# Slot-lookup stage of the expert-choice FFN: per-expert handshakes between the one-hot matmuls, the index arithmetic and the gathers

A Trainium2 kernel in raw Bass, reviewed for correctness before it was run.

## The reference

~~~python
import numpy as np
import jax
import jax.numpy as jnp
def _softmax(x, axis=-1):
    return jax.nn.softmax(x, axis=axis)
def _gelu(x):
    return jax.nn.gelu(x, approximate=True)
def _silu(x):
    return jax.nn.silu(x)
def _sigmoid(x):
    return jax.nn.sigmoid(x)
def _layernorm(x, axis=-1, eps=1e-05):
    m = jnp.mean(x, axis=axis, keepdims=True)
    v = jnp.var(x, axis=axis, keepdims=True)
    return (x - m) / jnp.sqrt(v + eps)
def _scatter_add(tgt, idx, src, axis=0):
    return tgt.at[idx].add(src)
def _segment_sum(src, seg, n):
    return jax.ops.segment_sum(src, seg, n)
kernel_name = 'mk_metaformer_d1_conv_nchw512_r4_369be5'
def setup_inputs(seed: int=0):
    np.random.seed(seed)
    _w = jnp.asarray
    def _rec_inputs():
        import jax
        import jax.numpy as jnp
        _gk = jax.random.key(seed)
        x = -0.000125 + 0.9999 * jax.random.normal(jax.random.fold_in(_gk, 1), (16, 128, 16, 16), jnp.float32)
        return x
    x = _rec_inputs()
    def _L0_conv_setup():
        import jax, jax.numpy as jnp
        import numpy as np
        EPS = 1e-08
        def _compute_W(V, C, eps=EPS):
            W = jnp.eye(C, dtype=V.dtype)
            def step(W, v):
                v = v / (jnp.linalg.norm(v) + eps)
                W = W - 2.0 * jnp.outer(v, v @ W)
                return (W, None)
            W, _ = jax.lax.scan(step, W, V)
            return W
        key = jax.random.key(seed)
        k1, k2 = jax.random.split(key)
        x = jax.random.normal(k1, (16, 128, 16, 16), dtype=jnp.float32)
        V = jax.random.normal(k2, (32, 128), dtype=jnp.float32)
        return {'x': x, 'V': V}
    _L0_conv_all = _L0_conv_setup()
    _L0_conv_in = {k: v for k, v in _L0_conv_all.items() if k in ('V',)}
    del _L0_conv_all
    def _L0_ffn_setup():
        import jax, jax.numpy as jnp
        import numpy as np
        NUM_EXPERTS = 32
        GROUP_SIZE = 4
        NUM_GROUPS = NUM_EXPERTS // GROUP_SIZE
        C_CAP = 1.0
        key = jax.random.key(seed)
        ks = jax.random.split(key, 5)
        B, S, H = (16, 512, 128)
        D_FF = int(H * 4 * (2.0 / 3.0))
        x = jax.random.normal(ks[0], (B, S, H), dtype=jnp.float32)
        W_router = jax.random.normal(ks[1], (H, NUM_EXPERTS), dtype=jnp.float32) * (1.0 / np.sqrt(H))
        b_router = jnp.zeros((NUM_EXPERTS,), dtype=jnp.float32)
        W_up = jax.random.normal(ks[2], (NUM_GROUPS, H, D_FF), dtype=jnp.float32) * (1.0 / np.sqrt(H))
        b_up = jnp.zeros((NUM_GROUPS, D_FF), dtype=jnp.float32)
        W_down = jax.random.normal(ks[3], (NUM_EXPERTS, D_FF, H), dtype=jnp.float32) * (1.0 / np.sqrt(D_FF))
        b_down = jnp.zeros((NUM_EXPERTS, H), dtype=jnp.float32)
        return {'x': x, 'W_router': W_router, 'b_router': b_router, 'W_up': W_up, 'b_up': b_up, 'W_down': W_down, 'b_down': b_down}
    _L0_ffn_all = _L0_ffn_setup()
    _L0_ffn_in = {k: v for k, v in _L0_ffn_all.items() if k in ('W_router', 'b_router', 'W_up', 'b_up', 'W_down', 'b_down')}
    del _L0_ffn_all
    return {'x': x, 'L0_conv_V': _L0_conv_in['V'], 'L0_ffn_W_router': _L0_ffn_in['W_router'], 'L0_ffn_b_router': _L0_ffn_in['b_router'], 'L0_ffn_W_up': _L0_ffn_in['W_up'], 'L0_ffn_b_up': _L0_ffn_in['b_up'], 'L0_ffn_W_down': _L0_ffn_in['W_down'], 'L0_ffn_b_down': _L0_ffn_in['b_down']}
def reference(x, L0_conv_V, L0_ffn_W_router, L0_ffn_b_router, L0_ffn_W_up, L0_ffn_b_up, L0_ffn_W_down, L0_ffn_b_down):
    import jax
    import jax.numpy as jnp
    def _L0_conv_ref(x, V):
        import jax, jax.numpy as jnp
        import numpy as np
        EPS = 1e-08
        def _compute_W(V, C, eps=EPS):
            W = jnp.eye(C, dtype=V.dtype)
            def step(W, v):
                v = v / (jnp.linalg.norm(v) + eps)
                W = W - 2.0 * jnp.outer(v, v @ W)
                return (W, None)
            W, _ = jax.lax.scan(step, W, V)
            return W
        B, C, H, Wd = x.shape
        W = _compute_W(V, C)
        return jnp.einsum('oc,bchw->bohw', W, x)
    def _L0_ffn_ref(x, W_router, b_router, W_up, b_up, W_down, b_down):
        import jax, jax.numpy as jnp
        import numpy as np
        NUM_EXPERTS = 32
        GROUP_SIZE = 4
        NUM_GROUPS = NUM_EXPERTS // GROUP_SIZE
        C_CAP = 1.0
        B, S, H = x.shape
        bs = B * S
        E = NUM_EXPERTS
        k = min(int(bs * C_CAP) // E, bs)
        xf = x.reshape(bs, H)
        h = xf @ W_router + b_router
        Sm = jax.nn.softmax(h, axis=-1)
        G_ek, idx_ek = jax.lax.top_k(Sm.T, k)
        tokens = xf[idx_ek]
        D_FF = W_up.shape[-1]
        tok_g = tokens.reshape(NUM_GROUPS, GROUP_SIZE, k, H)
        up = jnp.einsum('gjkh,ghf->gjkf', tok_g, W_up) + b_up[:, None, None, :]
        act = jax.nn.silu(up).reshape(E, k, D_FF)
        Eout = jnp.einsum('ekf,efh->ekh', act, W_down) + b_down[:, None, :]
        weighted = G_ek[..., None] * Eout
        y = jnp.zeros((bs, H), dtype=x.dtype).at[idx_ek.reshape(-1)].add(weighted.reshape(-1, H))
        return y.reshape(B, S, H)
    def _gn(v, G=32, eps=1e-05):
        B_, C_, H_, W_ = v.shape
        g = v.reshape(B_, G, C_ // G, H_, W_)
        m = jnp.mean(g, axis=(2, 3, 4), keepdims=True)
        s = jnp.var(g, axis=(2, 3, 4), keepdims=True)
        return ((g - m) / jnp.sqrt(s + eps)).reshape(v.shape)
    def _ln_c(v, eps=1e-06):
        m = jnp.mean(v, axis=1, keepdims=True)
        s = jnp.var(v, axis=1, keepdims=True)
        return (v - m) / jnp.sqrt(s + eps)
    def _ln_t(v, eps=1e-05):
        m = jnp.mean(v, axis=-1, keepdims=True)
        s = jnp.var(v, axis=-1, keepdims=True)
        return (v - m) / jnp.sqrt(s + eps)
    def _to_tokens(v):
        B_, C_, H_, W_ = v.shape
        return v.reshape(B_, C_, H_ * W_).transpose(0, 2, 1)
    def _from_tokens(t, like):
        B_, C_, H_, W_ = like.shape
        return t.transpose(0, 2, 1).reshape(B_, C_, H_, W_)
    x = x + _L0_conv_ref(_ln_c(x), L0_conv_V)
    t = _to_tokens(x)
    t = t + _L0_ffn_ref(_ln_t(t), L0_ffn_W_router, L0_ffn_b_router, L0_ffn_W_up, L0_ffn_b_up, L0_ffn_W_down, L0_ffn_b_down)
    x = _from_tokens(t, x)
    return x
_drawn_inputs = setup_inputs
def setup_inputs(seed=0):
    import zlib
    import numpy as np
    out = dict(_drawn_inputs(seed))
    spreads = {'L0_ffn_b_router': (0.0, 0.8), 'L0_ffn_b_up': (0.0, 0.8), 'L0_ffn_b_down': (0.0, 0.765)}
    factors = {}
    for name, (base, spread) in spreads.items():
        noise = np.random.default_rng([zlib.crc32(name.encode()), seed]).standard_normal(out[name].shape)
        drawn = base * np.exp(spread * noise) if base else spread * noise
        out[name] = jnp.asarray(drawn.astype(out[name].dtype))
    for name, factor in factors.items():
        out[name] = (out[name] * factor).astype(out[name].dtype)
    return out
~~~

## The kernel before

This version failed with a data race:

~~~text
PsumBankConflict: PSUM bank conflict (core 0): DVE READ(PZ) and the earlier PE WRITE(PZ) both use PSUM bank 0, partitions 0-31, and nothing orders them: the earlier instruction is PE instruction #152 and engine DVE is only synchronized with PE instructions through #151. Two engines may not access one 2048-byte PSUM bank within the same 32-partition quadrant at the same time, reads included and whether or not their bytes overlap (here partitions 0-127 on PE and 0-127 on DVE): the bank is one single-ported RAM per partition and the hardware does not arbitrate. On trn2 the NEFF runs to completion and NRT reports TRAINIUM_NC_ERROR_TYPE_PSUM_COLLISION (NRT_EXEC_COMPLETED_WITH_ERR, code 1004), a colliding read can return corrupted data and a colliding Activation or DVE write is mostly dropped; measured for every pairing of a PE write, an Activation read or write and a DVE read or write in one block, clean across quadrants and across banks. Order the two with a semaphore wait, or put them on different banks. (neuron-cc's scheduler fences such pairs, in a pass concourse does not run; Tile serializes the accesses to each PSUM bank.)
Prior Instruction I-1614 :  PE Matmult wait:S[onehot_ready]>=2 out=[dt.float32@PZ_set+256:[[2048, 128], [1, 129]]] in=[dt.bfloat16@cum_set+130:[[1040, 32], [1, 129]], dt.bfloat16@onehot_set+128:[[1024, 32], [1, 128]]] start_tensor_calc=True stop_tensor_calc=True tile_size=(32, 128) tile_position=(0, 0) 
[cut]
~~~

~~~python
import numpy as np
from contextlib import ExitStack
import concourse.bass as bass
from concourse import mybir
IMAGES, C, SIDE = 16, 128, 16
PIX = SIDE * SIDE
TOK = IMAGES * PIX
E = 32
K = TOK // E
GROUPS = 8
PER = E // GROUPS
DFF = 341
HH = 32
P = 128
CH = TOK // 512
TPC = 4
TILES = TOK // P
ROW = C + E
FF = [(0, 128), (128, 128), (256, DFF - 256)]
FR = DFF - 256
LEVELS = 5
FLOOR = 2.0 ** -102
EXP_ROUNDS = 7
MAN_ROUNDS = 23
C32 = {}
_at = 0
for _n, _w in [("ident", P), ("centre", P), ("two_eye", HH), ("merge", LEVELS * HH), ("tile_start", 1), ("slot_col", 1)]:
    C32[_n] = (_at, _at + _w)
    _at += _w
C32_COLS = _at
C16 = {}
_at = 0
for _n, _w in [("ident", P), ("tri", P), ("slots", P), ("keep", CH * P)]:
    C16[_n] = (_at, _at + _w)
    _at += _w
C16_COLS = _at
CH16 = {"same_expert": (0, P), "earlier_u": (P, 2 * P), "earlier_tile": (2 * P, 3 * P)}
CH16_COLS = 3 * P
def constants():
    from ml_dtypes import bfloat16
    i = np.arange(P)
    a = np.zeros((P, C32_COLS), np.float32)
    a[:, slice(*C32["ident"])] = np.eye(P)
    a[:, slice(*C32["centre"])] = np.eye(P) - 1.0 / P
    a[:HH, slice(*C32["two_eye"])] = 2 * np.eye(HH)
    r = np.arange(HH)
    for l in range(LEVELS):
        m = (r[:, None] >> (l + 1) == r[None, :] >> (l + 1)) & ((r[:, None] >> l & 1) == 0) & ((r[None, :] >> l & 1) == 1)
        a[:HH, C32["merge"][0] + l * HH:C32["merge"][0] + (l + 1) * HH] = m.T
    a[:, C32["tile_start"][0]] = (i % TILES) * P
    a[:, C32["slot_col"][0]] = i
    b = np.zeros((P, C16_COLS), np.float32)
    b[:, slice(*C16["ident"])] = np.eye(P)
    b[:, slice(*C16["tri"])] = i[:, None] <= i[None, :]
    b[:, slice(*C16["slots"])] = i[None, :]
    b[:, slice(*C16["keep"])] = (np.arange(CH * P) % P != 0)[None, :]
    h = np.zeros((P, CH16_COLS), np.float16)
    u, e = i // E, i % E
    h[:, 0:P] = e[:, None] == e[None, :]
    h[:, P:2 * P] = (e[:, None] == e[None, :]) & (u[:, None] < u[None, :])
    q, t = i // TILES, i % TILES
    h[:, 2 * P:] = (q[:, None] == q[None, :]) & (t[:, None] < t[None, :])
    return a, b.astype(bfloat16), h
def metaformer_block(nc, x, V, w_router, b_router, w_up, b_up, w_down, b_down, c32, c16, ch16, out):
    f32, bf16, f16, i32 = mybir.dt.float32, mybir.dt.bfloat16, mybir.dt.float16, mybir.dt.int32
    ALU, ACT, AX = mybir.AluOpType, mybir.ActivationFunctionType, mybir.AxisListType
    rows = nc.dram_tensor("token_rows", (TOK, ROW), f32, kind="Internal").ap()
    acc = [nc.dram_tensor(f"acc{i}", (TOK, C), f32, kind="Internal").ap() for i in range(2)]
    ctx = ExitStack()
    with ctx:
        def sb(name, shape, dt=f32):
            return ctx.enter_context(nc.sbuf_tensor(name, shape, dt))
        def pb(name, shape, dt=f32):
            return ctx.enter_context(nc.psum_tensor(name, shape, dt))
        def sem(name):
            return ctx.enter_context(nc.semaphore(name))
        k32 = sb("k32", [P, C32_COLS])
        k16 = sb("k16", [P, C16_COLS], bf16)
        kh16 = sb("kh16", [P, CH16_COLS], f16)
        def c_(name, n=P):
            return k32[0:n, slice(*C32[name])]
        ident, centre = c_("ident"), c_("centre")
        ident16 = k16[:, slice(*C16["ident"])]
        tri16 = k16[:, slice(*C16["tri"])]
        slots16 = k16[:, slice(*C16["slots"])]
        keep16 = k16[:, slice(*C16["keep"])]
        same_expert = kh16[:, 0:P]
        earlier_u = kh16[:, P:2 * P]
        earlier_tile = kh16[:, 2 * P:3 * P]
        X = sb("X", [P, CH, 512])
        v_raw = sb("v_raw", [HH, C])
        v_n = sb("v_n", [HH, C])
        v_sq = sb("v_sq", [HH, C])
        v_norm = sb("v_norm", [HH, 2])
        v_t = sb("v_t", [P, HH])
        gm = sb("gm", [HH, LEVELS, HH])
        Tm = sb("Tm", [HH, HH])
        Tt = sb("Tt", [HH, HH])
        Am = sb("Am", [HH, HH])
        b1 = sb("b1", [HH, C])
        b2 = sb("b2", [HH, C])
        wT = sb("wT", [P, P])
        wM = sb("wM", [P, P])
        router = sb("router", [P, E])
        router_b = sb("router_b", [P, E])
        wb = sb("wb", [P, E])
        stage_w = sb("stage_w", [P, C + 2 * E])
        bn1 = sb("bn1", [P, 2, TPC, 6])
        mv1 = sb("mv1", [P, 2, TPC, 2])
        rs1 = sb("rs1", [P, CH, TPC])
        ve1 = sb("ve1", [P, 2, TPC])
        bn2 = sb("bn2", [P, 2, TPC, 6])
        mv2 = sb("mv2", [P, 2, TPC, 2])
        rs2 = sb("rs2", [P, CH, TPC])
        nb2 = sb("nb2", [P, CH, TPC])
        ve2 = sb("ve2", [P, 2, TPC])
        mhalf = sb("mhalf", [P, TPC])
        xT = sb("xT", [P, 2, TPC, C])
        x1 = sb("x1", [P, TILES, C])
        xf = sb("xf", [P, TILES, C])
        lg = sb("lg", [P, 2, TPC, E])
        mx = sb("mx", [P, 2, TPC])
        pr = sb("pr", [P, 2, TPC, E])
        sm = sb("sm", [P, 2, TPC])
        rsm = sb("rsm", [P, 2, TPC])
        S = sb("S", [P, TILES, E])
        key = sb("key", [P, CH, P])
        junk = sb("junk", [P, CH * P], bf16)
        cand = sb("cand", [P, 1])
        step = sb("step", [P, 1])
        hit = sb("hit", [P, 1])
        cnt = sb("cnt", [P, 1], f16)
        gt = sb("gt", [P, CH * P], bf16)
        eq = sb("eq", [P, CH * P], bf16)
        rank = sb("rank", [P, CH, P], bf16)
        tie_tot = sb("tie_tot", [P, CH], f16)
        tie_inc = sb("tie_inc", [P, CH], f16)
        tie_exc = sb("tie_exc", [P, CH], f16)
        one8 = sb("one8", [P, CH])
        lim = sb("lim", [P, CH])
        tie_ok = sb("tie_ok", [P, CH, P], bf16)
        sel = sb("sel", [P, CH * P], bf16)
        selT = sb("selT", [P, E, TILES], bf16)
        tot = sb("tot", [P, GROUPS], f16)
        base = sb("base", [P, GROUPS])
        bend = sb("bend", [P, GROUPS])
        cum = sb("cum", [P, GROUPS, P + 2], bf16)
        after = sb("after", [P, GROUPS, P], bf16)
        onehot = sb("onehot", [P, GROUPS, P], bf16)
        junk2 = sb("junk2", [P, P], bf16)
        below = sb("below", [P, E])
        idx = sb("idx", [P, E], i32)
        wup = sb("wup", [P, GROUPS, DFF])
        bup = sb("bup", [P, 3, GROUPS])
        wdn = sb("wdn", [P, E, 2, C])
        wdn2 = sb("wdn2", [FR + 1, E, C])
        xg = sb("xg", [P, E, ROW])
        xgT = sb("xgT", [P, 2, 512])
        act = sb("act", [P, 2, 3, 512])
        eo = X[:, :, :].rearrange("p g (q c) -> p (g q) c", c=C)
        zero = sb("zero", [P, 1024])
        y0, y1, ysum, yo = x1, xf, x1, X
        PZ = pb("PZ", [P, 4, 512])
        PT = pb("PT", [P, 2, 512])
        PM = pb("PM", [P, 2, 512])
        s_const = sem("constants_loaded")
        s_v = sem("v_loaded")
        s_router = sem("router_loaded")
        s_x = [sem(f"x_loaded{g}") for g in range(CH)]
        s_wup = sem("w_up_loaded")
        s_wdn = sem("w_down_loaded")
        s_bup = sem("b_up_loaded")
        s_zero = sem("zero_ready")
        s_set = sem("w_setup_pe")
        s_setv = sem("w_setup_dve")
        s_seta = sem("w_setup_act")
        s_fill = sem("fills_ready")
        s_wst = sem("stage_w_ready")
        dch = sem("dve_chain")
        ach = sem("act_chain")
        pch = sem("pool_chain")
        s_xt = sem("x_transposed")
        s_xts = sem("x_transposed_in_sbuf")
        s_z = sem("mixed_ready")
        s_st1 = sem("channel_stats_ready")
        s_rs1 = sem("channel_rstd_ready")
        s_x1 = sem("residual_ready")
        s_st2 = sem("token_stats_ready")
        s_rs2 = sem("token_rstd_ready")
        s_xf = sem("normalised_ready")
        s_zfree = sem("mixed_used")
        s_lg = sem("logits_ready")
        s_exp = sem("exp_ready")
        s_S = sem("softmax_ready")
        s_sT = sem("softmax_transposed")
        s_key = sem("keys_ready")
        s_rows_x = sem("rows_x_stored")
        s_rows_s = sem("rows_s_stored")
        s_acc0 = sem("acc0_filled")
        s_acc1 = sem("acc1_filled")
        s_cnt = sem("counts_ready")
        s_sum = sem("count_sums_ready")
        s_tie = sem("tie_totals_ready")
        s_tieb = sem("tie_bases_ready")
        s_sel = sem("selection_ready")
        s_selp = sem("selection_transposed")
        s_selT = sem("selection_transposed_in_sbuf")
        s_cum = sem("prefix_counts_ready")
        s_tot = sem("tile_totals_ready")
        s_base = sem("tile_bases_ready")
        s_oh = sem("onehot_ready")
        s_find = sem("slot_rows_ready")
        s_idx = sem("indices_ready")
        s_g = [sem(f"gathered{g}") for g in range(GROUPS)]
        s_gT = sem("gathered_transposed")
        s_gTs = sem("gathered_transposed_in_sbuf")
        s_up = sem("up_ready")
        s_act = sem("activated")
        s_dn = sem("down_ready")
        s_eo = sem("expert_out_ready")
        s_sc = [sem(f"scattered{i}") for i in range(2)]
        s_y = [sem(f"y_loaded{g}") for g in range(CH)]
        s_ys = sem("y_summed")
        s_yT = sem("y_transposed")
        s_yo = sem("y_out_ready")
        s_out = sem("out_stored")
        block = ctx.enter_context(nc.Block())
        x_v = x.rearrange("(g b) c n -> g c b n", b=2)
        out_v = out.rearrange("(g b) c n -> g c b n", b=2)
        rows_v = rows.rearrange("(g u p) c -> g p u c", u=TPC, p=P)
        acc_v = [a.rearrange("(g u p) c -> g p u c", u=TPC, p=P) for a in acc]
        def per_chunk(t, g):
            return t[:, g * TPC:(g + 1) * TPC, :]
        @block.sync
        def _(sp):
            sp.dma_start(v_raw[:, :], V).then_inc(s_v, 16)
            sp.dma_start(k32[:, :], c32).then_inc(s_const, 16)
            for g in range(CH):
                sp.dma_start(X[:, g, :].rearrange("p (b n) -> p b n", b=2), x_v[g]).then_inc(s_x[g], 16)
                if g == 0:
                    sp.dma_start(k16[:, :], c16).then_inc(s_const, 16)
                    sp.dma_start(kh16[:, :], ch16).then_inc(s_const, 16)
            sp.dma_start(wup[:, :, :], w_up.rearrange("g c f -> c g f")).then_inc(s_wup, 16)
            for j, (f0, fn) in enumerate(FF):
                sp.dma_start(bup[0:fn, j, :], b_up[f0:f0 + fn, :]).then_inc(s_bup, 16)
            for j in range(2):
                sp.dma_start(wdn[:, :, j, :], w_down[:, j * P:(j + 1) * P, :].rearrange("e f c -> f e c")).then_inc(s_wdn, 16)
            sp.dma_start(wdn2[0:FR, :, :], w_down[:, 2 * P:DFF, :].rearrange("e f c -> f e c")).then_inc(s_wdn, 16)
            sp.dma_start(wdn2[FR:FR + 1, :, :], b_down.rearrange("(o e) c -> o e c", o=1)).then_inc(s_wdn, 16)
            sp.wait_ge(s_zero, 1)
            for q in range(4):
                sp.dma_start(acc[1][q * 1024:(q + 1) * 1024, :].rearrange("(p k) c -> p (k c)", p=P), zero[:, :]).then_inc(s_acc1, 16)
            for g in range(CH):
                sp.wait_ge(s_xf, TPC * (g + 1))
                sp.dma_start(rows_v[g, :, :, 0:C], per_chunk(xf, g)).then_inc(s_rows_x, 16)
            for i in range(2):
                sp.wait_ge(s_sc[i], 16 * (E // 2))
            for g in range(CH):
                sp.dma_start(per_chunk(y0, g), acc_v[0][g]).then_inc(s_y[g], 16)
                if g == 0:
                    sp.wait_ge(s_rows_x, 16 * CH)
                sp.dma_start(per_chunk(y1, g), acc_v[1][g]).then_inc(s_y[g], 16)
            for g in range(CH):
                sp.wait_ge(s_yo, g + 1)
                sp.dma_start(out_v[g], yo[:, g, :].rearrange("p (b n) -> p b n", b=2)).then_inc(s_out, 16)
            sp.wait_ge(s_out, 16 * CH)
        @block.gpsimd
        def _(pool):
            nch = [0]
            def link(ins):
                nch[0] += 1
                ins.then_inc(pch, 1)
                pool.wait_ge(pch, nch[0])
            nc.gpsimd.memset(zero[:, :], 0.0).then_inc(s_zero, 1)
            nc.gpsimd.memset(one8[:, :], 1.0).then_inc(s_fill, 1)
            nc.gpsimd.memset(act[:, :, :, :], 1.0).then_inc(s_fill, 1)
            link(nc.gpsimd.memset(mhalf[:, :], -0.5))
            for g in range(CH + 1):
                if g < CH:
                    pool.wait_ge(s_st1, g + 1)
                    link(nc.gpsimd.tensor_scalar(ve1[:, g % 2, :], mv1[:, g % 2, :, 1], 1e-6, None, ALU.add))
                    nc.gpsimd.tensor_tensor(rs1[:, g, :], ve1[:, g % 2, :], mhalf[:, :], ALU.pow).then_inc(s_rs1, 1)
                if g >= 1:
                    h = g - 1
                    pool.wait_ge(s_st2, h + 1)
                    link(nc.gpsimd.tensor_scalar(ve2[:, h % 2, :], mv2[:, h % 2, :, 1], 1e-5, None, ALU.add))
                    link(nc.gpsimd.tensor_tensor(rs2[:, h, :], ve2[:, h % 2, :], mhalf[:, :], ALU.pow))
                    link(nc.gpsimd.tensor_tensor(nb2[:, h, :], mv2[:, h % 2, :, 0], rs2[:, h, :], ALU.mult))
                    nc.gpsimd.tensor_scalar(nb2[:, h, :], nb2[:, h, :], -1.0, None, ALU.mult).then_inc(s_rs2, 1)
            for g in range(CH):
                pool.wait_ge(s_x1, TPC * (g + 1))
                pool.dma_start(acc_v[0][g], per_chunk(x1, g)).then_inc(s_acc0, 16)
            for g in range(CH):
                pool.wait_ge(s_S, g + 1)
                pool.dma_start(rows_v[g, :, :, C:ROW], per_chunk(S, g)).then_inc(s_rows_s, 16)
            def gather(g):
                pool.wait_ge(s_idx, g + 1)
                for e in range(g * PER, (g + 1) * PER):
                    nc.gpsimd.indirect_dma_start(
                        out=xg[:, e, :], out_offset=None, in_=rows[:, :],
                        in_offset=bass.IndirectOffsetOnAxis(ap=idx[:, e:e + 1], axis=0)).then_inc(s_g[g], 16)
            def scatter(g):
                for e in range(g * PER, (g + 1) * PER):
                    pool.wait_ge(s_eo, e + 1)
                    if e >= 2:
                        pool.wait_ge(s_sc[e % 2], 16 * (e // 2))
                    nc.gpsimd.indirect_dma_start(
                        out=acc[e % 2][:, :], out_offset=bass.IndirectOffsetOnAxis(ap=idx[:, e:e + 1], axis=0),
                        in_=eo[:, e, :], in_offset=None, compute_op=ALU.add).then_inc(s_sc[e % 2], 16)
            pool.wait_ge(s_rows_x, 16 * CH)
            pool.wait_ge(s_rows_s, 16 * CH)
            gather(0)
            gather(1)
            pool.wait_ge(s_acc0, 16 * CH)
            pool.wait_ge(s_acc1, 16 * 4)
            for g in range(GROUPS):
                if g + 2 < GROUPS:
                    gather(g + 2)
                scatter(g)
        @block.scalar
        def _(a):
            nch = [0]
            def link(ins):
                nch[0] += 1
                ins.then_inc(ach, 1)
                a.wait_ge(ach, nch[0])
            a.dma_start(router[:, :], w_router).then_inc(s_router, 16)
            a.dma_start(router_b[:, :], b_router.rearrange("(o e) -> o e", o=1).to_broadcast([P, E])).then_inc(s_router, 16)
            a.wait_ge(s_v, 16)
            link(nc.scalar.activation(v_sq[:, :], v_raw[:, :], ACT.Square, accum_out=v_norm[:, 0:1]))
            nc.scalar.activation(v_norm[:, 1:2], v_norm[:, 0:1], ACT.Sqrt).then_inc(s_seta, 1)
            def normalise(g):
                a.wait_ge(s_rs2, g + 1)
                for u in range(TPC):
                    nc.scalar.activation(xf[:, g * TPC + u, :], x1[:, g * TPC + u, :], ACT.Identity,
                                         bias=nb2[:, g, u:u + 1], scale=rs2[:, g, u:u + 1]).then_inc(s_xf, 1)
            def exps(g):
                a.wait_ge(s_lg, g + 1)
                if g >= 2:
                    a.wait_ge(s_S, g - 1)
                nc.scalar.activation(pr[:, g % 2, :, :], lg[:, g % 2, :, :], ACT.Exp).then_inc(s_exp, 1)
            def copy_x(g):
                a.wait_ge(s_xt, g + 1)
                if g >= 2:
                    a.wait_ge(s_x1, TPC * (g - 1))
                nc.scalar.activation(xT[:, g % 2, :, :], PT[:, g % 2, :].rearrange("p (u c) -> p u c", u=TPC), ACT.Copy).then_inc(s_xts, 1)
            for g in range(CH + 2):
                if g < CH:
                    copy_x(g)
                if 1 <= g <= CH:
                    normalise(g - 1)
                if g >= 2:
                    exps(g - 2)
            for g in range(GROUPS):
                a.wait_ge(s_gT, g + 1)
                if g >= 2:
                    a.wait_ge(s_up, 3 * (g - 1))
                nc.scalar.activation(xgT[:, g % 2, :], PT[:, 0, :], ACT.Copy).then_inc(s_gTs, 1)
                if g == 0:
                    a.wait_ge(s_bup, 48)
                    a.wait_ge(s_fill, 2)
                for j, (f0, fn) in enumerate(FF):
                    a.wait_ge(s_up, 3 * g + j + 1)
                    if g >= 2 and j == 0:
                        a.wait_ge(s_dn, PER * (g - 1))
                    src = PT[0:fn, 1, :] if (3 * g + j) % 2 == 0 else PM[0:fn, 0, :]
                    nc.scalar.activation(act[0:fn, g % 2, j, :], src, ACT.Silu, bias=bup[0:fn, j, g:g + 1]).then_inc(s_act, 1)
            for g in range(CH):
                a.wait_ge(s_yT, g + 1)
                nc.scalar.activation(yo[:, g, :], PT[:, g % 2, :], ACT.Copy).then_inc(s_yo, 1)
        @block.vector
        def _(v):
            nch = [0]
            def link(ins):
                nch[0] += 1
                ins.then_inc(dch, 1)
                v.wait_ge(dch, nch[0])
            v.wait_ge(s_seta, 1)
            link(nc.vector.tensor_scalar(v_norm[:, 1:2], v_norm[:, 1:2], 1e-8, None, ALU.add))
            link(nc.vector.reciprocal(v_norm[:, 0:1], v_norm[:, 1:2]))
            nc.vector.tensor_scalar(v_n[:, :], v_raw[:, :], v_norm[:, 0:1], None, ALU.mult).then_inc(s_setv, 1)
            v.wait_ge(s_set, 1)
            nc.vector.tensor_copy(v_t[:, :], PM[:, 0, 0:HH]).then_inc(s_setv, 1)
            v.wait_ge(s_const, 48)
            nc.vector.tensor_copy(Tm[:, :], c_("two_eye", HH))
            nc.vector.tensor_copy(Tt[:, :], c_("two_eye", HH))
            v.wait_ge(s_set, 2)
            nc.vector.tensor_tensor(gm[:, :, :], PM[0:HH, 1, 0:HH].unsqueeze(1).to_broadcast([HH, LEVELS, HH]),
                                    c_("merge", HH).rearrange("p (l h) -> p l h", l=LEVELS), ALU.mult).then_inc(s_setv, 1)
            for l in range(LEVELS):
                v.wait_ge(s_set, 3 + 2 * l)
                nc.vector.tensor_copy(Am[:, :], PM[0:HH, 0, 0:HH]).then_inc(s_setv, 1)
                v.wait_ge(s_set, 4 + 2 * l)
                nc.vector.tensor_tensor(Tm[:, :], Tm[:, :], PM[0:HH, 1, 0:HH], ALU.subtract)
                nc.vector.tensor_tensor(Tt[:, :], Tt[:, :], PM[0:HH, 1, HH:2 * HH], ALU.subtract).then_inc(s_setv, 1)
            n = 2 + 2 * LEVELS
            v.wait_ge(s_set, n + 1)
            nc.vector.tensor_copy(b1[:, :], PM[0:HH, 0, 0:C])
            nc.vector.tensor_copy(b2[:, :], PM[0:HH, 0, C:2 * C]).then_inc(s_setv, 1)
            v.wait_ge(s_set, n + 2)
            nc.vector.tensor_tensor(wT[:, :], ident, PM[:, 1, 0:C], ALU.subtract)
            nc.vector.tensor_tensor(wM[:, :], ident, PM[:, 1, C:2 * C], ALU.subtract)
            nc.vector.tensor_copy(stage_w[:, C + E:C + 2 * E], PM[:, 1, 2 * C:2 * C + E]).then_inc(s_setv, 1)
            v.wait_ge(s_set, n + 3)
            nc.vector.tensor_copy(stage_w[:, 0:C], PM[:, 0, 0:C])
            nc.vector.tensor_copy(wb[:, :], PM[:, 0, C:C + E]).then_inc(s_setv, 1)
            v.wait_ge(s_set, n + 4)
            nc.vector.tensor_copy(stage_w[:, C:C + E], PM[:, 1, 0:E]).then_inc(s_wst, 1)
            def stats1(g):
                v.wait_ge(s_xts, g + 1)
                for u in range(TPC):
                    ins = nc.vector.bn_stats(bn1[:, g % 2, u, :], xT[:, g % 2, u, :])
                link(ins)
                if g >= 2:
                    v.wait_ge(s_rs1, g - 1)
                for u in range(TPC):
                    ins = nc.vector.bn_aggr(mv1[:, g % 2, u, :], bn1[:, g % 2, u, :])
                ins.then_inc(s_st1, 1)
            def zview(g, lo, n):
                return PZ[:, 2 * (g % 2):2 * (g % 2) + 2, 0:2 * (C + 2 * E)].rearrange("p k (w c) -> p k w c", w=2)[:, :, :, lo:lo + n]
            def residual(g):
                v.wait_ge(s_z, g + 1)
                v.wait_ge(s_rs1, g + 1)
                for u in range(TPC):
                    z = PZ[:, 2 * (g % 2) + u // 2, (u % 2) * (C + 2 * E):(u % 2) * (C + 2 * E) + C]
                    nc.vector.scalar_tensor_tensor(x1[:, g * TPC + u, :], z, rs1[:, g, u:u + 1], xT[:, g % 2, u, :],
                                                   ALU.mult, ALU.add).then_inc(s_x1, 1)
                v.wait_ge(s_x1, TPC * (g + 1))
                for u in range(TPC):
                    ins = nc.vector.bn_stats(bn2[:, g % 2, u, :], x1[:, g * TPC + u, :])
                link(ins)
                if g >= 2:
                    v.wait_ge(s_rs2, g - 1)
                for u in range(TPC):
                    ins = nc.vector.bn_aggr(mv2[:, g % 2, u, :], bn2[:, g % 2, u, :])
                ins.then_inc(s_st2, 1)
            def b4(t):
                return t.unsqueeze(2).to_broadcast([P, TPC, E])
            def b22(t):
                return t.rearrange("p (k w) -> p k w", k=2).unsqueeze(3).to_broadcast([P, 2, 2, E])
            def logits(g):
                L = lg[:, g % 2, :, :]
                L22 = L.rearrange("p (k w) e -> p k w e", k=2)
                link(nc.vector.tensor_tensor(L22, zview(g, C, E), b22(rs1[:, g, :]), ALU.mult))
                ins = nc.vector.tensor_tensor(L22, L22, zview(g, C + E, E), ALU.add)
                ins.then_inc(s_zfree, 1)
                v.wait_ge(s_zfree, g + 1)
                v.wait_ge(s_rs2, g + 1)
                link(nc.vector.tensor_tensor(L, L, b4(rs2[:, g, :]), ALU.mult))
                link(nc.vector.tensor_tensor(L, L, router_b[:, :].unsqueeze(1).to_broadcast([P, TPC, E]), ALU.add))
                link(nc.vector.tensor_reduce(mx[:, g % 2, :], L, AX.X, ALU.max))
                nc.vector.tensor_tensor(L, L, b4(mx[:, g % 2, :]), ALU.subtract).then_inc(s_lg, 1)
            def softmax(g):
                v.wait_ge(s_exp, g + 1)
                link(nc.vector.tensor_reduce(sm[:, g % 2, :], pr[:, g % 2, :, :], AX.X, ALU.add))
                link(nc.vector.reciprocal(rsm[:, g % 2, :], sm[:, g % 2, :]))
                nc.vector.tensor_tensor(per_chunk(S, g), pr[:, g % 2, :, :], b4(rsm[:, g % 2, :]), ALU.mult).then_inc(s_S, 1)
            def keys(g):
                v.wait_ge(s_sT, g + 1)
                nc.vector.tensor_scalar(key[:, g, :], PM[:, g % 2, 0:P], FLOOR, None, ALU.max).then_inc(s_key, 1)
            v.wait_ge(s_router, 32)
            for g in range(CH + 3):
                if g < CH:
                    stats1(g)
                if 1 <= g <= CH:
                    residual(g - 1)
                    logits(g - 1)
                if 2 <= g <= CH + 1:
                    softmax(g - 2)
                if g >= 3:
                    keys(g - 3)
            v.wait_ge(s_key, CH)
            link(nc.vector.memset(cand[:, :], FLOOR * 2.0 ** 64))
            keyf = key[:, :, :].rearrange("p g n -> p (g n)")
            def count():
                nc.vector.tensor_scalar(junk[:, :], keyf, cand[:, 0:1], None, ALU.is_ge, ALU.add, accum_out=cnt[:, 0:1]).then_inc(s_cnt, 1)
            for j in range(EXP_ROUNDS):
                count()
                v.wait_ge(s_sum, j + 1)
                f = 2.0 ** (2 ** (EXP_ROUNDS - 2 - j)) if j < EXP_ROUNDS - 1 else 1.0
                inv = 1.0 / f if j < EXP_ROUNDS - 1 else 0.5
                link(nc.vector.tensor_scalar(hit[:, :], PM[:, 0, 0:1], float(K), float(np.float32(f - inv)), ALU.is_ge, ALU.mult))
                link(nc.vector.scalar_tensor_tensor(cand[:, :], hit[:, :], inv, cand[:, :], ALU.add, ALU.mult))
            link(nc.vector.tensor_scalar(step[:, :], cand[:, :], 0.5, None, ALU.mult))
            link(nc.vector.tensor_scalar(cand[:, :], cand[:, :], 1.5, None, ALU.mult))
            base_n = nch[0]
            with v.Fori(0, MAN_ROUNDS - 1) as i:
                count()
                v.wait_ge(s_sum, i + EXP_ROUNDS + 1)
                nc.vector.tensor_scalar(hit[:, :], PM[:, 0, 0:1], float(K), 0.5, ALU.is_ge, ALU.subtract).then_inc(dch, 1)
                v.wait_ge(dch, i * 2 + base_n + 1)
                nc.vector.scalar_tensor_tensor(cand[:, :], hit[:, :], step[:, 0:1], cand[:, :], ALU.mult, ALU.add)
                nc.vector.tensor_scalar(step[:, :], step[:, :], 0.5, None, ALU.mult).then_inc(dch, 1)
                v.wait_ge(dch, i * 2 + base_n + 2)
            nch[0] = base_n + 2 * (MAN_ROUNDS - 1)
            count()
            v.wait_ge(s_sum, EXP_ROUNDS + MAN_ROUNDS)
            link(nc.vector.tensor_scalar(hit[:, :], PM[:, 0, 0:1], float(K), -1.0, ALU.is_ge, ALU.add))
            link(nc.vector.scalar_tensor_tensor(cand[:, :], hit[:, :], step[:, 0:1], cand[:, :], ALU.mult, ALU.add))
            nc.vector.tensor_scalar(gt[:, :], keyf, cand[:, 0:1], None, ALU.is_gt, ALU.add, accum_out=cnt[:, 0:1]).then_inc(s_cnt, 1)
            link(nc.vector.tensor_scalar(eq[:, :], keyf, cand[:, 0:1], None, ALU.is_equal))
            link(nc.vector.tensor_tensor_scan(rank[:, :, :].rearrange("p g n -> p (g n)"), keep16, eq[:, :], 0.0, ALU.mult, ALU.add))
            link(nc.vector.tensor_copy(tie_tot[:, :], rank[:, :, P - 1]))
            v.wait_ge(s_fill, 2)
            link(nc.vector.tensor_tensor_scan(tie_inc[:, :], one8[:, :], tie_tot[:, :], 0.0, ALU.mult, ALU.add))
            nc.vector.tensor_tensor(tie_exc[:, :], tie_inc[:, :], tie_tot[:, :], ALU.subtract).then_inc(s_tie, 1)
            v.wait_ge(s_tieb, 1)
            link(nc.vector.tensor_scalar(lim[:, :], PM[:, 1, 0:CH], -1.0, float(K), ALU.mult, ALU.add))
            link(nc.vector.tensor_scalar(lim[:, :], lim[:, :], PM[:, 0, 0:1], None, ALU.subtract))
            link(nc.vector.tensor_tensor(tie_ok[:, :, :], rank[:, :, :], lim[:, :].unsqueeze(2).to_broadcast([P, CH, P]), ALU.is_le))
            link(nc.vector.tensor_tensor(eq[:, :], eq[:, :], tie_ok[:, :, :].rearrange("p g n -> p (g n)"), ALU.mult))
            nc.vector.tensor_tensor(sel[:, :], gt[:, :], eq[:, :], ALU.add).then_inc(s_sel, 1)
            v.wait_ge(s_selp, 1)
            nc.vector.tensor_copy(selT[:, :, :].rearrange("p e (g u) -> p g u e", u=TPC),
                                  PT[:, 0, :].bitcast(bf16).rearrange("p (g u e) -> p g u e", g=CH, u=TPC)).then_inc(s_selT, 1)
            v.wait_ge(s_cum, 1)
            link(nc.vector.tensor_copy(tot[:, :], PZ[:, 0:2, :].rearrange("p k (g n) -> p (k g) n", n=P)[:, :, P - 1]))
            nc.vector.tensor_copy(cum[:, :, P:P + 1], c_("tile_start").unsqueeze(1).to_broadcast([P, GROUPS, 1])).then_inc(s_tot, 1)
            v.wait_ge(s_base, 1)
            link(nc.vector.tensor_copy(base[:, :], PM[:, 1, 0:GROUPS]))
            nc.vector.tensor_tensor(bend[:, :], base[:, :], tot[:, :], ALU.add)
            link(nc.vector.tensor_tensor(cum[:, :, 0:P], PZ[:, 0:2, :].rearrange("p k (g n) -> p (k g) n", n=P),
                                         base[:, :].unsqueeze(2).to_broadcast([P, GROUPS, P]), ALU.add))
            for g in range(GROUPS):
                link(nc.vector.tensor_scalar(after[:, g, :], slots16, base[:, g:g + 1], None, ALU.is_ge))
                nc.vector.scalar_tensor_tensor(onehot[:, g, :], slots16, bend[:, g:g + 1], after[:, g, :], ALU.is_lt, ALU.mult).then_inc(s_oh, 1)
            for g in range(GROUPS):
                o = (g % 2) * 256
                v.wait_ge(s_find, g + 1)
                for q in range(PER):
                    e = g * PER + q
                    ins = nc.vector.tensor_scalar(junk2[:, :], PZ[:, q, o:o + P], c_("slot_col"), None, ALU.is_le, ALU.add,
                                                  accum_out=below[:, e:e + 1])
                link(ins)
                nc.vector.tensor_tensor(idx[:, g * PER:(g + 1) * PER], below[:, g * PER:(g + 1) * PER], PZ[:, :, o + P], ALU.add).then_inc(s_idx, 1)
            for e in range(E):
                v.wait_ge(s_dn, e + 1)
                nc.vector.tensor_scalar(eo[:, e, :], PM[:, 1, (e % PER) * C:(e % PER + 1) * C], xg[:, e, C + e:C + e + 1], None, ALU.mult).then_inc(s_eo, 1)
            for g in range(CH):
                v.wait_ge(s_y[g], 32)
                nc.vector.tensor_tensor(per_chunk(ysum, g), per_chunk(y0, g), per_chunk(y1, g), ALU.add).then_inc(s_ys, 1)
        @block.tensor
        def _(pe):
            mm = nc.tensor.matmul
            pe.wait_ge(s_const, 48)
            pe.wait_ge(s_setv, 1)
            nc.tensor.transpose(PM[:, 0, 0:HH], v_n[:, :], c_("ident", HH)[:, 0:HH]).then_inc(s_set, 1)
            pe.wait_ge(s_setv, 2)
            mm(PM[0:HH, 1, 0:HH], v_t[:, :], v_t[:, :], start=True, stop=True).then_inc(s_set, 1)
            pe.wait_ge(s_setv, 3)
            for l in range(LEVELS):
                mm(PM[0:HH, 0, 0:HH], gm[:, l, :], Tm[:, :], start=True, stop=True).then_inc(s_set, 1)
                pe.wait_ge(s_setv, 4 + 2 * l)
                mm(PM[0:HH, 1, 0:HH], Tt[:, :], Am[:, :], start=True, stop=True)
                mm(PM[0:HH, 1, HH:2 * HH], Am[:, :], Tt[:, :], start=True, stop=True).then_inc(s_set, 1)
                pe.wait_ge(s_setv, 5 + 2 * l)
            n = 3 + 2 * LEVELS
            mm(PM[0:HH, 0, 0:C], Tt[:, :], v_n[:, :], start=True, stop=True)
            mm(PM[0:HH, 0, C:2 * C], Tm[:, :], v_n[:, :], start=True, stop=True).then_inc(s_set, 1)
            pe.wait_ge(s_setv, n + 1)
            pe.wait_ge(s_router, 32)
            mm(PM[:, 1, 0:C], v_n[:, :], b1[:, :], start=True, stop=True)
            mm(PM[:, 1, C:2 * C], v_n[:, :], b2[:, :], start=True, stop=True)
            mm(PM[:, 1, 2 * C:2 * C + E], centre, router[:, :], start=True, stop=True).then_inc(s_set, 1)
            pe.wait_ge(s_setv, n + 2)
            mm(PM[:, 0, 0:C], centre, wT[:, :], start=True, stop=True)
            mm(PM[:, 0, C:C + E], wM[:, :], stage_w[:, C + E:C + 2 * E], start=True, stop=True).then_inc(s_set, 1)
            pe.wait_ge(s_setv, n + 3)
            mm(PM[:, 1, 0:E], centre, wb[:, :], start=True, stop=True).then_inc(s_set, 1)
            def keys_transpose(g):
                pe.wait_ge(s_S, g + 1)
                if g >= 2:
                    pe.wait_ge(s_key, g - 1)
                nc.tensor.transpose(PM[:, g % 2, 0:P], per_chunk(S, g).rearrange("p u e -> p (u e)"), ident).then_inc(s_sT, 1)
            def x_transpose(g):
                pe.wait_ge(s_x[g], 16)
                if g >= 2:
                    pe.wait_ge(s_xts, g - 1)
                for u in range(TPC):
                    ins = nc.tensor.transpose(PT[:, g % 2, u * P:(u + 1) * P], X[:, g, u * P:(u + 1) * P], ident)
                ins.then_inc(s_xt, 1)
            x_transpose(0)
            x_transpose(1)
            pe.wait_ge(s_wst, 1)
            for g in range(CH + 2):
                if g < CH:
                    if g >= 2:
                        x_transpose(g)
                        pe.wait_ge(s_zfree, g - 1)
                    W_ = C + 2 * E
                    for u in range(TPC):
                        ins = mm(PZ[:, 2 * (g % 2) + u // 2, (u % 2) * W_:(u % 2 + 1) * W_], X[:, g, u * P:(u + 1) * P], stage_w[:, :],
                                 start=True, stop=True)
                    ins.then_inc(s_z, 1)
                if g >= 2:
                    keys_transpose(g - 2)
            pe.wait_ge(s_key, CH)
            with pe.Fori(0, EXP_ROUNDS + MAN_ROUNDS) as i:
                pe.wait_ge(s_cnt, i + 1)
                mm(PM[:, 0, 0:1], same_expert, cnt[:, 0:1], start=True, stop=True).then_inc(s_sum, 1)
            pe.wait_ge(s_cnt, EXP_ROUNDS + MAN_ROUNDS + 1)
            mm(PM[:, 0, 0:1], same_expert, cnt[:, 0:1], start=True, stop=True)
            pe.wait_ge(s_tie, 1)
            mm(PM[:, 1, 0:CH], same_expert, tie_exc[:, :], start=True, stop=False)
            mm(PM[:, 1, 0:CH], earlier_u, tie_tot[:, :], start=False, stop=True).then_inc(s_tieb, 1)
            pe.wait_ge(s_sel, 1)
            for g in range(CH):
                ins = nc.tensor.transpose(PT[:, 0, :].bitcast(bf16)[:, g * P:(g + 1) * P], sel[:, g * P:(g + 1) * P], ident16)
            ins.then_inc(s_selp, 1)
            pe.wait_ge(s_selT, 1)
            for g in range(GROUPS):
                ins = mm(PZ[:, g // 4, (g % 4) * P:(g % 4 + 1) * P], selT[:, g * PER:(g + 1) * PER, :].rearrange("p e t -> p (e t)"), tri16,
                         start=True, stop=True)
            ins.then_inc(s_cum, 1)
            pe.wait_ge(s_tot, 1)
            mm(PM[:, 1, 0:GROUPS], earlier_tile, tot[:, :], start=True, stop=True).then_inc(s_base, 1)
            for g in range(GROUPS):
                pe.wait_ge(s_oh, g + 1)
                if g >= 2:
                    pe.wait_ge(s_idx, g - 1)
                for q in range(PER):
                    r = slice(q * TILES, (q + 1) * TILES)
                    ins = mm(PZ[:, q, (g % 2) * 256:(g % 2) * 256 + P + 1], onehot[r, g, :], cum[r, g, 0:P + 1], start=True, stop=True)
                ins.then_inc(s_find, 1)
            def gathered_transpose(g):
                pe.wait_ge(s_g[g], 16 * PER)
                if g >= 1:
                    pe.wait_ge(s_gTs, g)
                for q in range(PER):
                    ins = nc.tensor.transpose(PT[:, 0, q * P:(q + 1) * P], xg[:, g * PER + q, 0:C], ident)
                ins.then_inc(s_gT, 1)
            def up(g):
                pe.wait_ge(s_gTs, g + 1)
                for j, (f0, fn) in enumerate(FF):
                    n = 3 * g + j
                    if n >= 2:
                        pe.wait_ge(s_act, n - 1)
                    dst = PT[0:fn, 1, :] if n % 2 == 0 else PM[0:fn, 0, :]
                    mm(dst, wup[:, g, f0:f0 + fn], xgT[:, g % 2, :], start=True, stop=True).then_inc(s_up, 1)
            def down(g):
                pe.wait_ge(s_act, 3 * (g + 1))
                for q in range(PER):
                    e = g * PER + q
                    if g >= 1:
                        pe.wait_ge(s_eo, e - PER + 1)
                    for j in range(3):
                        w = wdn[:, e, j, :] if j < 2 else wdn2[:, e, :]
                        k = P if j < 2 else FR + 1
                        ins = mm(PM[:, 1, q * C:(q + 1) * C], act[0:k, g % 2, j, q * P:(q + 1) * P], w, start=(j == 0), stop=(j == 2))
                    ins.then_inc(s_dn, 1)
            pe.wait_ge(s_wup, 16)
            pe.wait_ge(s_wdn, 64)
            for g in range(GROUPS + 1):
                if g < GROUPS:
                    gathered_transpose(g)
                    up(g)
                if g >= 1:
                    down(g - 1)
            for g in range(CH):
                pe.wait_ge(s_ys, g + 1)
                if g >= 2:
                    pe.wait_ge(s_yo, g - 1)
                for u in range(TPC):
                    ins = nc.tensor.transpose(PT[:, g % 2, u * P:(u + 1) * P], ysum[:, g * TPC + u, :], ident)
                ins.then_inc(s_yT, 1)
_INS = ["x", "L0_conv_V", "L0_ffn_W_router", "L0_ffn_b_router", "L0_ffn_W_up", "L0_ffn_b_up", "L0_ffn_W_down", "L0_ffn_b_down"]
def kernel(**inputs):
    import concourse.bacc as bacc
    from concourse.bass_utils import run_bass_kernel_spmd as run
    nc = bacc.Bacc("TRN2", target_bir_lowering=False, num_devices=1)
    arrays = {name: np.ascontiguousarray(inputs[name]) for name in _INS}
    arrays["x"] = arrays["x"].reshape(IMAGES, C, PIX)
    arrays["L0_ffn_b_up"] = np.ascontiguousarray(arrays["L0_ffn_b_up"].T)
    arrays.update(zip(("const_f32", "const_bf16", "const_f16"), constants()))
    args = [nc.dram_tensor(f"in_{n}", a.shape, mybir.dt.from_np(a.dtype), kind="ExternalInput").ap() for n, a in arrays.items()]
    out = nc.dram_tensor("out_0", (IMAGES, C, PIX), mybir.dt.float32, kind="ExternalOutput").ap()
    metaformer_block(nc, *args, out)
    r = run(nc, [{f"in_{n}": a for n, a in arrays.items()}], core_ids=[0])
    return r.results[0]["out_0"].reshape(IMAGES, C, SIDE, SIDE)
~~~

## The change

The change reworks the stage that turns each expert's 128 slots into token indices. Each one-hot matmul now signals `s_find` on its own and writes the same columns of its own PSUM bank. The Vector engine finishes one expert's index per signal. The next matmul into that bank waits for the index of the expert four places earlier, and each gather waits for its own index column.

~~~diff
--- before.py
+++ after.py
@@ -293,10 +293,10 @@
             for g in range(CH):
                 pool.wait_ge(s_S, g + 1)
                 pool.dma_start(rows_v[g, :, :, C:ROW], per_chunk(S, g)).then_inc(s_rows_s, 16)
             def gather(g):
-                pool.wait_ge(s_idx, g + 1)
                 for e in range(g * PER, (g + 1) * PER):
+                    pool.wait_ge(s_idx, e + 1)
                     nc.gpsimd.indirect_dma_start(
                         out=xg[:, e, :], out_offset=None, in_=rows[:, :],
                         in_offset=bass.IndirectOffsetOnAxis(ap=idx[:, e:e + 1], axis=0)).then_inc(s_g[g], 16)
             def scatter(g):
@@ -523,17 +523,13 @@
                                          base[:, :].unsqueeze(2).to_broadcast([P, GROUPS, P]), ALU.add))
             for g in range(GROUPS):
                 link(nc.vector.tensor_scalar(after[:, g, :], slots16, base[:, g:g + 1], None, ALU.is_ge))
                 nc.vector.scalar_tensor_tensor(onehot[:, g, :], slots16, bend[:, g:g + 1], after[:, g, :], ALU.is_lt, ALU.mult).then_inc(s_oh, 1)
-            for g in range(GROUPS):
-                o = (g % 2) * 256
-                v.wait_ge(s_find, g + 1)
-                for q in range(PER):
-                    e = g * PER + q
-                    ins = nc.vector.tensor_scalar(junk2[:, :], PZ[:, q, o:o + P], c_("slot_col"), None, ALU.is_le, ALU.add,
-                                                  accum_out=below[:, e:e + 1])
-                link(ins)
-                nc.vector.tensor_tensor(idx[:, g * PER:(g + 1) * PER], below[:, g * PER:(g + 1) * PER], PZ[:, :, o + P], ALU.add).then_inc(s_idx, 1)
+            for e in range(E):
+                v.wait_ge(s_find, e + 1)
+                link(nc.vector.tensor_scalar(junk2[:, :], PZ[:, e % PER, 0:P], c_("slot_col"), None, ALU.is_le, ALU.add,
+                                             accum_out=below[:, e:e + 1]))
+                nc.vector.tensor_tensor(idx[:, e:e + 1], below[:, e:e + 1], PZ[:, e % PER, P:P + 1], ALU.add).then_inc(s_idx, 1)
             for e in range(E):
                 v.wait_ge(s_dn, e + 1)
                 nc.vector.tensor_scalar(eo[:, e, :], PM[:, 1, (e % PER) * C:(e % PER + 1) * C], xg[:, e, C + e:C + e + 1], None, ALU.mult).then_inc(s_eo, 1)
             for g in range(CH):
@@ -615,14 +611,13 @@
             pe.wait_ge(s_tot, 1)
             mm(PM[:, 1, 0:GROUPS], earlier_tile, tot[:, :], start=True, stop=True).then_inc(s_base, 1)
             for g in range(GROUPS):
                 pe.wait_ge(s_oh, g + 1)
-                if g >= 2:
-                    pe.wait_ge(s_idx, g - 1)
                 for q in range(PER):
+                    if g >= 1:
+                        pe.wait_ge(s_idx, (g - 1) * PER + q + 1)
                     r = slice(q * TILES, (q + 1) * TILES)
-                    ins = mm(PZ[:, q, (g % 2) * 256:(g % 2) * 256 + P + 1], onehot[r, g, :], cum[r, g, 0:P + 1], start=True, stop=True)
-                ins.then_inc(s_find, 1)
+                    mm(PZ[:, q, 0:P + 1], onehot[r, g, :], cum[r, g, 0:P + 1], start=True, stop=True).then_inc(s_find, 1)
             def gathered_transpose(g):
                 pe.wait_ge(s_g[g], 16 * PER)
                 if g >= 1:
                     pe.wait_ge(s_gTs, g)
~~~

## The check

The check is the build for the chip, then a run in the instruction-level simulator with its race detector on. The run must end, and the outputs must be finite and agree with the reference within bounds. The ways it can end:

A. it passes
B. a data race: two accesses to the same memory (SBUF, PSUM or DRAM) that nothing orders, a PSUM bank conflict among them
C. a semaphore race: a wait that different increments can meet, or an increment or clear that is not ordered with a wait and can change what the wait sees
D. deadlock or hang: instructions wait on each other for ever, whether the build finds the cycle, the simulator stops, or the run times out
E. NaN or inf turns up in an output or on the way
F. wrong values: finite, but they differ from the reference by more than the check allows
G. a read of memory that was never written or still holds another tile's data, or an access out of bounds
H. the build refuses the kernel: no space, an operand or instruction that the hardware rules do not allow, or a check of the builder such as low-precision accumulation
I. the chip stops the program with an error

## The review, before the run

**Find stage, PZ banks.** `PZ` is [128, 4, 512] f32, so each `q` is one bank.
- PE writes bank `q` for expert e = 4g+q, and DVE reads it after `v.wait_ge(s_find, e + 1)`.
- The next write to that bank follows `pe.wait_ge(s_idx, (g - 1) * PER + q + 1)`, the index of expert e-4. Both DVE reads of that expert are done by then, because the first is linked and the second carries the increment.
- While DVE reads bank 1, PE may write bank 0, which is allowed.
- The first writes to banks 0 and 1 follow `s_oh >= 1`, which comes after the linked `cum` addition that read those banks. The reported conflict is closed.

**Counts.** `s_find` and `s_idx` both reach 32. Matmul e needs `s_idx >= e-3`, and DVE step e needs `s_find >= e+1`, so there is no cycle. Every one-hot is issued before the lookup loop, so `s_oh` cannot block.

**Gather.** `pool.wait_ge(s_idx, e + 1)` covers column e. Later index writes touch other columns. `s_g[g]` collects 4 x 16 = 64, and only the total is awaited. `rows` is complete through both 128-count waits.

**Shapes and numerics of the lookup.** `idx[:, e:e+1]`, `below[:, e:e+1]` and `PZ[:, e % PER, P:P+1]` are all [128, 1], with only one PSUM input. Counts up to 128 and multiples of 128 up to 3968 are exact in bf16.

**FFN, up half.**
- `PT[:, 0, :]` is rewritten only after `s_gTs >= g`.
- The alternating banks `PT[:, 1]` and `PM[:, 0]` wait for `s_act >= n-1`.
- `xgT` and `act` reuse is covered by `s_up` and `s_dn`.
- Row 85 of `act` keeps its 1.0 for the bias row.
- These are safe.

**FFN, down half: least trust.** All four experts of a group write one bank: `mm(PM[:, 1, q * C:(q + 1) * C], ...)`. Four times 128 f32 is 2048 bytes, exactly one bank, on partitions 0-127.
- Each expert signals separately with `ins.then_inc(s_dn, 1)`. DVE then reads `PM[:, 1, (e % PER) * C:(e % PER + 1) * C]` after `v.wait_ge(s_dn, e + 1)`.
- For g = 0 PE has no wait between experts. After the third matmul of expert 0 raises `s_dn` to 1, PE goes straight on to expert 1 in columns 128-255. DVE starts reading columns 0-127.
- DVE is synchronised with PE only through expert 0's last matmul, and PE has no wait on that read.
- For g >= 1, `pe.wait_ge(s_eo, e - PER + 1)` protects only the same columns. When PE writes e = 4 it knows that eo 0 is done, while DVE may still be reading e = 1, 2 or 3 in that bank.
- The columns are disjoint, but the Trainium skill's PSUM page says that two engines collide on a bank and 32-partition quadrant even at disjoint columns. The failure already reported had the same pattern: a column split inside a bank.
- By then DVE has finished its lookup loop and is parked on `s_dn`, so the accesses meet on the first group.

**Scatter and tail.**
- The two accumulators each serialise on `16 * (e // 2)`, and their fills are awaited.
- `eo` and `yo` alias `X`. PE's reads of `X` precede `s_dn`, and the scatters finish before the y loads.
- The `y0`/`x1` and `y1`/`xf` reuse is ordered through `s_sc` and `s_rows_x`.
- The output counts match: 8 x 16 = 128.

Everything on the path before the down projection closes. The down projection is reached before any output exists to compare, so its bank conflict should be the first report.

Chances: A 4%, B 90%, C 1%, D 1%, E 0.5%, F 2%, G 0.5%, H 0.5%, I 0.5%.

Forecast: B.

## The result

The version failed with a data race.

~~~text
PsumBankConflict: PSUM bank conflict (core 0): DVE READ(PM) and the earlier PE WRITE(PM) both use PSUM bank 7, partitions 0-31, and nothing orders them: the earlier instruction is PE instruction #205 and engine DVE is only synchronized with PE instructions through #196. Two engines may not access one 2048-byte PSUM bank within the same 32-partition quadrant at the same time, reads included and whether or not their bytes overlap (here partitions 0-127 on PE and 0-127 on DVE): the bank is one single-ported RAM per partition and the hardware does not arbitrate. On trn2 the NEFF runs to completion and NRT reports TRAINIUM_NC_ERROR_TYPE_PSUM_COLLISION (NRT_EXEC_COMPLETED_WITH_ERR, code 1004), a colliding read can return corrupted data and a colliding Activation or DVE write is mostly dropped; measured for every pairing of a PE write, an Activation read or write and a DVE read or write in one block, clean across quadrants and across banks. Order the two with a semaphore wait, or put them on different banks. (neuron-cc's scheduler fences such pairs, in a pass concourse does not run; Tile serializes the accesses to each PSUM bank.)
Prior Instruction I-1809 :  PE Matmult out=[dt.float32@PM_set+896:[[1024, 128], [1, 128]]] in=[dt.float32@wdn2_set+384:[[4096, 86], [1, 128]], dt.float32@act_set+1408:[[3072, 86], [1, 128]]] start_tensor_calc=False stop_tensor_calc=True tile_size=(128, 128) tile_position=(0, 0)  update:S[down_ready]++1
Current Instruction I-1436 : DVE TensorScalarPtr wait:S[down_ready]>=1 out=[dt.float32@X_set:[[4096, 128], [1, 128]]] in=[dt.float32@PM_set+512:[[1024, 128], [1, 128]], dt.float32@xg_set+128:[[5120, 128], [1, 1]]] op0=AluOpType.mult reverse0=False op1=AluOpType.bypass reverse1=False apply_transpose=False is_tensor_scalar_addr=False is_scalar_tensor_tensor=False is_tensor_tensor_scan=False negate_second_output=False  update:S[expert_out_ready]++1
~~~

## The repair

A later version passed the same check. Against the failing version:

~~~diff
--- before.py
+++ after.py
@@ -531,7 +531,7 @@
                 nc.vector.tensor_tensor(idx[:, e:e + 1], below[:, e:e + 1], PZ[:, e % PER, P:P + 1], ALU.add).then_inc(s_idx, 1)
             for e in range(E):
                 v.wait_ge(s_dn, e + 1)
-                nc.vector.tensor_scalar(eo[:, e, :], PM[:, 1, (e % PER) * C:(e % PER + 1) * C], xg[:, e, C + e:C + e + 1], None, ALU.mult).then_inc(s_eo, 1)
+                nc.vector.tensor_scalar(eo[:, e, :], PZ[:, e % PER, 0:C], xg[:, e, C + e:C + e + 1], None, ALU.mult).then_inc(s_eo, 1)
             for g in range(CH):
                 v.wait_ge(s_y[g], 32)
                 nc.vector.tensor_tensor(per_chunk(ysum, g), per_chunk(y0, g), per_chunk(y1, g), ALU.add).then_inc(s_ys, 1)
@@ -641,8 +641,9 @@
                     for j in range(3):
                         w = wdn[:, e, j, :] if j < 2 else wdn2[:, e, :]
                         k = P if j < 2 else FR + 1
-                        ins = mm(PM[:, 1, q * C:(q + 1) * C], act[0:k, g % 2, j, q * P:(q + 1) * P], w, start=(j == 0), stop=(j == 2))
+                        ins = mm(PZ[:, q, 0:C], act[0:k, g % 2, j, q * P:(q + 1) * P], w, start=(j == 0), stop=(j == 2))
                     ins.then_inc(s_dn, 1)
+            pe.wait_ge(s_idx, E)
             pe.wait_ge(s_wup, 16)
             pe.wait_ge(s_wdn, 64)
             for g in range(GROUPS + 1):
~~~

## Which parts matter

Each of these was run through the same check:

- only the part of the repair at lines 534 to 534 (from `nc.vector.tensor_scalar(eo[:, e, :], PM[:, 1, (e % PER) * C:(e % PER +`) of the failing version: gave wrong values ("output 0 (16, 128, 16, 16): relative error 9.422e+00 (under 2e-2 is asked for); farthest at (15, 11, 8, 9): 82.52012634277344 for -2.8839950561523438")
- only the part of the repair at lines 644 to 646 (from `ins = mm(PM[:, 1, q * C:(q + 1) * C], act[0:k, g % 2, j, q * P:(q + 1)`) of the failing version: read memory that it had not written, or went out of bounds ("RuntimeError: Attempt to read data for psum tensor PM (id: 3) accessed memory that's partially uninitialized")

## Why

**The fault.** `down(g)` puts four experts into one PSUM bank:

`ins = mm(PM[:, 1, q * C:(q + 1) * C], act[0:k, g % 2, j, q * P:(q + 1) * P], w, start=(j == 0), stop=(j == 2))`

Four times 128 float32 columns is 2048 bytes, one whole bank on all 128 partitions. `PZ` takes four banks and `PT` two, so `PM[:, 1]` is bank 7, as the message says.

Each expert raises `s_dn` on its own with `ins.then_inc(s_dn, 1)`. DVE reads that expert's quarter of the bank after `v.wait_ge(s_dn, e + 1)`.

For g = 0 the branch `if g >= 1:` skips the only PE wait in the loop. PE therefore writes experts 1, 2 and 3 without regard to DVE's read of expert 0.

**How the message comes about.**
- The PE write is at `PM_set+896`, which is 512 + 384: bank 1 of `PM`, q = 3. `wdn2_set+384` is e = 3. `act_set+1408` is 2 * 512 + 384, so j = 2 and q = 3. This is the last matmul of expert 3 in `down(0)`.
- The DVE read is at `PM_set+512` with `xg_set+128`, which is expert 0.
- DVE is synchronised through #196 and the write is #205. The gap of nine is three experts times three matmuls, so #196 is the last matmul of expert 0, the one that raised `s_dn` to 1.

For g >= 1, `pe.wait_ge(s_eo, e - PER + 1)` guards only the same columns. When expert 4 is written, DVE may still be reading expert 1, 2 or 3 from that bank. This is the same fault by the code, but the message does not show it.

These lines are the same in the version before the change. That version stopped earlier, on `PZ`.

**What the repair does.** `mm(PZ[:, q, 0:C], ...)` gives each of the four experts its own bank, and DVE reads `PZ[:, e % PER, 0:C]`. While DVE reads bank q, PE may write the other banks. The old `s_eo` wait now guards a whole bank, because the previous user of bank q is expert e - 4. This cures the fault rather than silencing the check.

The two ends must move together, and the runs of parts show it:
- With line 534 alone, DVE reads `PZ` while the products still go to `PM`. By the code `PZ` then holds leftover slot-lookup results, which are finite, and the run gave a relative error of 9.422.
- With lines 644 to 646 alone, the products go to `PZ` and DVE still reads `PM[:, 1]`. By the code, columns 288 to 511 of that bank had never been written: the widest earlier use there ends at `2 * C + E` = 288. Expert 2's columns 256 to 383 are then partly unwritten. The message says "partially uninitialized" but names no column.

**The added wait.** `pe.wait_ge(s_idx, E)` has nothing to do with the reported conflict. By the code, the move to `PZ` creates the need for it. The last lookup matmul waits only for `s_idx` 28, so without the new line the first down projections could meet DVE's lookup reads for experts 28 to 31. Removing this wait alone was not run, and both partial runs leave its need unsettled.

**What has nothing to do with it.** The reworked lookup and gather lines stay unchanged in the version that passed.

## On a chip

It can do harm on a chip: the Trainium skill's PSUM page reports that a TensorE write and a VectorE read overlapping in one bank and quadrant raised the collision error even at disjoint columns, with reads mostly returning wrong data. Here nothing in the code keeps the two apart, so the expert outputs in `eo` could be corrupted and the run could end with status 1004. Whether they overlap in a given run depends on timing, and this kernel was not run on a chip.

## The review in hindsight

The review was right. The deciding step was to carry the bank count beyond the edited lines: "Four times 128 f32 is 2048 bytes, exactly one bank", followed by "For g = 0 PE has no wait between experts." It also saw that the wait for g >= 1 protects columns and not the bank.

One claim was not backed by a line: "By then DVE has finished its lookup loop and is parked on `s_dn`". The strongest order on PE before `down(0)` is `pe.wait_ge(s_idx, (g - 1) * PER + q + 1)`, which reaches 28, so DVE may still be working on experts 28 to 31. This did not alter the forecast, because the lookup uses `PZ` and the conflict is in `PM`. It is, however, the very order that the repair added with `pe.wait_ge(s_idx, E)` once `PZ` was used again.

The review expected expert 1's write to meet the read. The message names expert 3's last matmul, in the same unguarded stretch.

## What to carry to other kernels

When a PSUM bank conflict is repaired in one stage, look through every other stage for the same pattern: several results packed into one bank, each signalled separately, with a reader on another engine. A wait that guards the same columns does not guard the bank; count what the writer knows of every reader of that bank. When a stage is moved to other banks, move writer and reader together, and check that the banks' earlier readers are ordered before the new writes.
